# A change to a kernel

A Trainium2 kernel in raw Bass. Each change is traced through the code before it is run; then its result is given, and at the end why.

## The inputs

From the reference program:

~~~python
kernel_name = 'mk_xattn_seq_d4_seqx_r8_d173a5'
~~~

The reference program's inputs, by name, type and shape:

~~~text
x: float32 [4, 256, 256]
ctx_2048: float32 [4, 256, 256]
mask_BxS2_bf1: bool [4, 256]
mask_Bx1xSxS2_ff0: float32 [4, 1, 256, 256]
L0_xattn_Wq: float32 [256, 256]
L0_xattn_Wk: float32 [256, 256]
L0_xattn_Wv: float32 [256, 256]
L0_xattn_Wo: float32 [256, 256]
L0_xattn_ln_gamma: float32 [256]
L0_xattn_ln_beta: float32 [256]
L0_xattn_gate: float32 [1]
L1_xattn_ln1_w: float32 [256]
L1_xattn_ln1_b: float32 [256]
L1_xattn_ln2_w: float32 [256]
L1_xattn_ln2_b: float32 [256]
L1_xattn_maa_x: float32 [256]
L1_xattn_maa_w: float32 [256]
L1_xattn_maa_k: float32 [256]
L1_xattn_maa_v: float32 [256]
L1_xattn_maa_r: float32 [256]
L1_xattn_maa_g: float32 [256]
L1_xattn_maa_w1: float32 [256, 160]
L1_xattn_maa_w2: float32 [5, 32, 256]
L1_xattn_time_decay: float32 [256]
L1_xattn_decay_w1: float32 [256, 64]
L1_xattn_decay_w2: float32 [64, 256]
L1_xattn_faaaa: float32 [32, 8, 1]
L1_xattn_Wr: float32 [256, 256]
L1_xattn_Wk: float32 [256, 256]
L1_xattn_Wv: float32 [256, 256]
L1_xattn_Wg: float32 [256, 256]
L1_xattn_Wo: float32 [256, 256]
L1_xattn_gn_w: float32 [256]
L1_xattn_gn_b: float32 [256]
L1_xattn_fmaa_k: float32 [256]
L1_xattn_fmaa_r: float32 [256]
L1_xattn_fWk: float32 [256, 256]
L1_xattn_fWr: float32 [256, 256]
L1_xattn_fWv: float32 [256, 256]
L2_xattn_Wq: float32 [256, 256]
L2_xattn_bq: float32 [256]
L2_xattn_Wk: float32 [256, 64]
L2_xattn_bk: float32 [64]
L2_xattn_Wv: float32 [256, 64]
L2_xattn_bv: float32 [64]
L2_xattn_Wo: float32 [256, 256]
L2_xattn_bo: float32 [256]
L2_xattn_gamma: float32 [256]
L2_xattn_beta: float32 [256]
L3_xattn_ln1_scale: float32 [256]
L3_xattn_ln1_offset: float32 [256]
L3_xattn_wq1: float32 [256, 2048]
L3_xattn_bq1: float32 [2048]
L3_xattn_wk1: float32 [256, 2048]
L3_xattn_bk1: float32 [2048]
L3_xattn_wv1: float32 [256, 2048]
L3_xattn_bv1: float32 [2048]
L3_xattn_wo1: float32 [2048, 256]
L3_xattn_bo1: float32 [256]
L3_xattn_bias_k1: float32 [1, 1, 16, 128]
L3_xattn_bias_v1: float32 [1, 1, 16, 128]
L3_xattn_ln2_scale: float32 [256]
L3_xattn_ln2_offset: float32 [256]
L3_xattn_wq2: float32 [256, 2048]
L3_xattn_bq2: float32 [2048]
L3_xattn_wk2: float32 [256, 2048]
L3_xattn_bk2: float32 [2048]
L3_xattn_wv2: float32 [256, 2048]
L3_xattn_bv2: float32 [2048]
L3_xattn_wo2: float32 [2048, 256]
L3_xattn_bo2: float32 [256]
L3_xattn_bias_k2: float32 [1, 1, 16, 128]
L3_xattn_bias_v2: float32 [1, 1, 16, 128]
L3_xattn_ln_mlp_scale: float32 [256]
L3_xattn_ln_mlp_offset: float32 [256]
L3_xattn_w_fc1: float32 [256, 1024]
L3_xattn_b_fc1: float32 [1024]
L3_xattn_w_fc2: float32 [1024, 256]
L3_xattn_b_fc2: float32 [256]
~~~

## The kernel

This version passes the check below. Parts that the changes do not touch are left out, as marked.

~~~python
from contextlib import ExitStack
import numpy as np
import concourse.bass as bass
from concourse import mybir
ALU = mybir.AluOpType
ACT = mybir.ActivationFunctionType
AX_X = mybir.AxisListType.X
F32 = mybir.dt.float32
BF16 = mybir.dt.bfloat16
U8 = mybir.dt.uint8
P = 128
B, S, C = 4, 256, 256
N = B * S
TQ = S // P
KC = C // P
# ... lines 16 to 20 left out
HEADS1, DIM1, MIX, DMIX, DDEC = 32, 8, 5, 32, 64
# ... lines 22 to 25 left out
BF16_ONES = float(np.array([0x3f803f80], np.uint32).view(np.float32)[0])
# ... lines 27 to 36 left out
class Chain:
    def __init__(self, eng, sem):
        self.eng, self.sem, self.n = eng, sem, 0
    def link(self, ins):
        self.n += 1
        ins.then_inc(self.sem, 1)
        self.eng.wait_ge(self.sem, self.n)
def build(nc, d, out):
    with ExitStack() as ctx:
        def sb(name, shape, dt=F32):
            return ctx.enter_context(nc.sbuf_tensor(name, shape, dt))
# ... lines 48 to 50 left out
            return ctx.enter_context(nc.semaphore(name))
        J0, J1, S0, S1 = (bank(n) for n in ("J0", "J1", "S0", "S1"))
        TT, OO = (ctx.enter_context(nc.psum_tensor(n, [P, 1024], F32)) for n in ("TT", "OO"))
        T0, T1, O0, O1 = TT[:, 0:512], TT[:, 512:1024], OO[:, 0:512], OO[:, 512:1024]
# ... lines 55 to 61 stand in the diff
        ctxT = sb("ctxT", [P, KC, N])
        weights_a = sb("weights_a", [P, 4 * 4096 + HEADS3])
        early = sb("early", [P, 4 * 4096 + HEADS3])
        km0 = sb("km0", [P, 16 * S])
# ... lines 66 to 84 left out
        WEIGHTS = ["L0_q", "L0_k", "L0_v", "L0_o", "L1_r", "L1_k", "L1_v", "L1_g", "L1_o", "L1_fk", "L1_fr",
# ... lines 86 to 165 left out
        QK = sb("QK", [P, 2, 2, 260])
# ... lines 167 to 196 left out
        def take_variance(dve, chain, eps, rstd, var_ready):
# ... lines 198 to 200 left out
            dve.tensor_scalar(rstd[:, :, :], moments[:, :, 1:2], eps, None, ALU.add).then_inc(var_ready, 1)
# ... lines 202 to 214 left out
        def step(name):
            if name not in steps:
                steps[name] = sem(name)
            return steps[name]
# ... lines 219 to 246 left out
        def project(pe, bank_, weight, moving, n_out, done_sem):
# ... lines 248 to 251 left out
            if done_sem is not None:
                mm.then_inc(done_sem, 1)
        def project_tokens(pe, bank_, src, weight, n, done_sem):
            for t in range(TQ):
                for k in range(KC):
                    mm = pe.matmul(bank_[:, t * S:t * S + n], src[:, k, t * P:(t + 1) * P], weight(k),
                                   start=(k == 0), stop=(k == KC - 1))
            mm.then_inc(done_sem, 1)
# ... lines 260 to 303 left out
        def front_act(layer, act, b, bank_x, bank_a):
# ... lines 305 to 309 left out
            if layer in (0, 2):
                act.activation(hT[:, :, 0:S], two(bank_x), ACT.Copy).then_inc(hT_ready, 1)
# ... lines 312 to 336 left out
        def fetch_q(dve, a, g, h):
            scale = float(DIM3) ** -0.5
            dve.wait_ge(qk_done, g + 1)
            dve.tensor_scalar(QK[:, h % 2, 0, 0:S], J0[:, 0:S], head_cols(f"bq{a + 1}")[:, h:h + 1],
                              scale, ALU.add, ALU.mult).then_inc(q_ready, 1)
        def bias_rows_pool(pool, a):
            pool.memset(dm, 0.0).then_inc(dm_ready, 1)
            pool.wait_ge(dm_ready, 3 * a + 1)
            pool.tensor_tensor(dm[:, 0:HEADS3 * 33 - 32:33], head_cols(f"bias_v{a + 1}"), head_cols(f"bv{a + 1}"),
                               ALU.subtract).then_inc(dm_ready, 1)
# ... lines 347 to 355 left out
        def bias_rows_act(act, a, bank_):
            act.wait_ge(v17_done, a + 1)
            act.activation(v17[a], bank_[:, 0:C], ACT.Copy).then_inc(v17_ready, 1)
# ... lines 359 to 440 left out
        def split0(eng, n, ready, done_sem, turn, step_sem, at):
            eng.wait_ge(ready, turn)
            exact, rest, parts = exact0[n], rest0[n], parts0[n]
            eng.tensor_tensor(rest, exact, parts[:, 0, :], ALU.subtract).then_inc(step_sem, 1)
            eng.wait_ge(step_sem, at + 1)
            eng.tensor_copy(parts[:, 1, :], rest).then_inc(step_sem, 1)
            eng.wait_ge(step_sem, at + 2)
            eng.tensor_tensor(parts[:, 2, :], rest, parts[:, 1, :], ALU.subtract).then_inc(done_sem, 1)
# ... lines 449 to 479 left out
        def stacked_first():
            def pe_program(pe):
# ... lines 482 to 556 left out
                pe.wait_ge(loaded["ident"], 16)
# ... lines 558 to 632 left out
            def act_program(act):
                def fetch_x(b, bank_):
# ... lines 635 to 637 left out
                    act.activation(hT[:, :, 0:S], two(bank_), ACT.Copy).then_inc(h0_ready, 1)
# ... lines 639 to 646 left out
                def fetch_keys(b, bank_):
# ... lines 648 to 652 left out
                    act.activation(parts0["k"][:, 0, :], bank_[:, :], ACT.Copy).then_inc(keys0_ready, 1)
# ... lines 654 to 668 left out
                def fetch_maxima(m):
# ... lines 670 to 672 left out
                    act.activation(max_rows0, O1[0:PARTS * HEADS_AT, 0:S], ACT.Copy).then_inc(max0_rows_ready, 1)
                    act.wait_ge(max0_rows_ready, m + 1)
                    act.dma_start(q_rows0[m % 4][ROWS0:ROWS0 + PARTS, 1, :, :], max_rows0).then_inc(max0_landed, 16)
                def copy_od(n):
# ... lines 677 to 679 left out
                    act.activation(QT[:, :, :], two(J1), ACT.Copy).then_inc(od0_copied, 1)
                def fetch_on(n):
# ... lines 682 to 684 left out
                    act.activation(OT[:, n % 2, :], J0[:, 0:S], ACT.Copy).then_inc(ot0_ready, 1)
# ... lines 686 to 723 left out
            def pool_program(pool):
# ... lines 725 to 739 left out
                def split_maxima(m):
# ... lines 741 to 747 left out
                    for a in range(PARTS - 1):
# ... lines 749 to 753 left out
                        if a == 0:
                            pool.tensor_tensor(max_work0, max_work0, part, ALU.subtract).then_inc(max0_step, 1)
                            pool.wait_ge(max0_step, at + 4)
                    pool.tensor_tensor(max_split0[:, :, 2 * HEADS_AT:], max_work0,
                                       max_split0[:, :, HEADS_AT:2 * HEADS_AT], ALU.subtract).then_inc(max0_split, 1)
# ... lines 759 to 777 left out
            def dve_program(dve):
# ... lines 779 to 816 left out
                def add_out(b):
                    dve.wait_ge(out0_done, b + 1)
                    x_b = x_of(b).rearrange("p t c -> p (t c)")
                    dve.scalar_tensor_tensor(out=x_b, in0=J0[:, :], scalar=gate[:, 1:2], in1=x_b,
                                             op0=ALU.mult, op1=ALU.add).then_inc(x0_added, 1)
# ... lines 822 to 830 left out
                dve.tensor_scalar(mask0, mask_bytes, 1.0, BIG, ALU.subtract, ALU.mult).then_inc(mask_ready, 1)
                dve.tensor_scalar(mask0T, mask_bytesT, 1.0, BIG, ALU.subtract, ALU.mult).then_inc(mask_ready, 1)
                dve.wait_ge(mask_ready, 2)
                dve.tensor_scalar(mask0, mask0, 2.0, None, ALU.mult).then_inc(mask_ready, 1)
                dve.tensor_scalar(mask0T, mask0T, 2.0, None, ALU.mult).then_inc(mask_ready, 1)
# ... lines 836 to 872 left out
        UNITS = B * HEADS3
# ... lines 874 to 878 left out
        def project_ahead(pe, bank_, u):
            a, b, t, quarter, h, pair = unit(u)
# ... lines 881 to 889 left out
        def copy_ahead(act, bank_, u):
# ... lines 891 to 894 left out
            if h is None:
                act.activation(ahead_out[:, u % 2, :], bank_[:, :], ACT.Copy).then_inc(ahead_copied, 1)
# ... lines 897 to 899 left out
        def store_ahead(sp, u):
            a, b, t, quarter, h, pair = unit(u)
# ... lines 902 to 951 left out
        def split_into(pool, exact, parts, rest_, n, at, done_sem):
            pool.tensor_tensor(rest_[0:n, :], exact[0:n, :], parts[0][0:n, :], ALU.subtract).then_inc(split_step, 1)
# ... lines 954 to 1056 left out
        def stacked_attention():
# ... lines 1058 to 1217 left out
            def act_program(act):
# ... lines 1219 to 1229 left out
                def fetch_maxima(m):
# ... lines 1231 to 1233 left out
                    act.activation(max_rows, J0[0:PARTS * SLOTS2, 0:S], ACT.Copy).then_inc(max_rows_ready, 1)
                    act.wait_ge(max_rows_ready, m + 1)
                    act.dma_start(q_rows[m // 2 % 2][72:72 + PARTS, m % 2, :, :], max_rows).then_inc(max_landed, 16)
                def copy_od(n):
# ... lines 1238 to 1240 left out
                    act.activation(QT[:, :, :], two(J1), ACT.Copy).then_inc(od_copied, 1)
                def fetch_on(n, bank_):
# ... lines 1243 to 1245 left out
                    act.activation(OT[:, n % 2, :], bank_[:, 0:S], ACT.Copy).then_inc(ot2_ready, 1)
                def fetch_x2(b):
                    act.wait_ge(x2_flipped, b)
                    act.activation(hT[:, :, 0:S], two(J0), ACT.Copy).then_inc(h2_ready, 1)
# ... lines 1250 to 1277 left out
            def pool_program(pool):
                def split_maxima(m):
# ... lines 1280 to 1284 left out
                    pool.tensor_scalar(max_work, src, -1.0, 0.0, ALU.mult, ALU.add).then_inc(max_work_step, 1)
                    pool.wait_ge(max_work_step, at + 1)
                    for a in range(PARTS - 1):
# ... lines 1288 to 1292 left out
                        if a == 0:
                            pool.tensor_tensor(max_work, max_work, part, ALU.subtract).then_inc(max_work_step, 1)
                            pool.wait_ge(max_work_step, at + 4)
                    pool.tensor_tensor(max_split[:, :, 2 * SLOTS2:], max_work, max_split[:, :, SLOTS2:2 * SLOTS2],
                                       ALU.subtract).then_inc(max_split_ready, 1)
                def add_mask(at):
                    b, kt = at // CHUNKS2 // 2, chunk_order[at % CHUNKS2][0]
                    both = shifted[at % 2].rearrange("p (a n) -> p a n", a=4)
                    pool.wait_ge(copied2, act_halves(2 * at + 1))
                    pool.tensor_tensor(both, both, mask2T[:, b * TQ + kt, :].unsqueeze(1).to_broadcast([P, 4, S]),
                                       ALU.add).then_inc(summed2, 1)
                def scale_out(b):
# ... lines 1305 to 1307 left out
                    pool.tensor_tensor(xn[:, :, :], xn[:, :, :], gamma, ALU.mult).then_inc(gamma_step, 1)
                    pool.wait_ge(gamma_step, b + 1)
                    pool.tensor_tensor(x_of(b), xn[:, :, :], beta, ALU.add).then_inc(scaled2, 1)
# ... lines 1311 to 1345 left out
            def dve_program(dve):
# ... lines 1347 to 1369 left out
                def fetch_values(b):
# ... lines 1371 to 1376 left out
                    for t in range(TQ):
                        for j in range(2):
                            ins = dve.tensor_tensor(v_pad[b % 2][:, t, :, j, 8 * j:8 * j + 8], src[:, t, :, j, :],
                                                    bias[:, :, j, :], ALU.add)
                    ins.then_inc(values2_ready, 1)
                def normalise(n, bank_):
# ... lines 1383 to 1389 left out
                    dve.tensor_tensor(On[:, 0, :].rearrange("p (a j d) -> p a j d", j=2, d=DIM2),
                                      od[:, :, 0:16].rearrange("p a (j d) -> p a j d", j=2),
                                      sums_.unsqueeze(3).to_broadcast([P, 16, 2, DIM2]), ALU.mult)\
                        .then_inc(on2_ready, 1)
                def add_out(b, bank_):
# ... lines 1395 to 1397 left out
                    dve.tensor_tensor(xn[:, :, :], two(bank_), x_of(b), ALU.add).then_inc(x2_added, 1)
                    dve.wait_ge(x2_added, b + 1)
                def add_bias():
                    bo = row("L2_xattn_bo").unsqueeze(1).to_broadcast([P, TQ, C])
                    chain.link(dve.tensor_tensor(xn[:, :, :], xn[:, :, :], bo, ALU.add))
# ... lines 1403 to 1439 left out
                add_out(B - 1, O0)
# ... lines 1441 to 1448 left out
        EACH = UNITS // B
        IN_SCAN = 8
        def rwkv_block():
# ... lines 1452 to 1456 left out
            exp_ready, decay_ready = step("exp_ready"), step("decay_ready")
            k_done, v_done, r_done, g_done = (step(f"rwkv_{n}_done") for n in "kvrg")
            k_ready, v_ready, r_ready, g_ready = (step(f"rwkv_{n}_ready") for n in "kvrg")
# ... lines 1460 to 1465 stand in the diff
            yg_ready, yg_flipped, ygT_ready = step("yg_ready"), step("yg_flipped"), step("ygT_ready")
            out_done, x_ready = step("out_done"), step("x_ready")
            xc_flipped, xc_ready, sxc_ready = step("xc_flipped"), step("xc_ready"), step("sxc_ready")
            xk2_ready, xr2_ready = step("xk2_ready"), step("xr2_ready")
            fk_done, fr_done, relu_ready = step("fk_done"), step("fr_done"), step("relu_ready")
            kk_ready, rr_ready, fv_done = step("kk_ready"), step("rr_ready"), step("fv_done")
# ... lines 1472 to 1477 left out
            def scratch(half, at, n=KC * S):
                return [km0[:, :], km1][half][:, at:at + n]
            def pair(v):
                return v.rearrange("p (a n) -> p a n", a=2)
# ... lines 1482 to 1488 stand in the diff
                return weights_a[:, i * 520:i * 520 + n]
            xcT = pair(late(0, KC * (S + 1)))
            sxc, xk2, xr2, relu, kk, rr, ygT = (pair(late(i)) for i in range(1, 8))
            xc = late(8).rearrange("p (t c) -> p t c", t=TQ)
            start = scratch(1, 3588, KC * DIM1).rearrange("p (a j) -> p a j", a=2)
# ... lines 1494 to 1498 left out
            ruk = pair(PT[:, 1, :])
            v_tok = V
            yv = probs[:, 0, 0:512]
            tmp = probs[:, 1, 0:512]
            yv3, tmp3 = (v.rearrange("p (h j) -> p h j", j=DIM1) for v in (yv, tmp))
# ... lines 1504 to 1506 left out
            mix_banks = [S0, S1, T1, O0, O1]
            gated_w, gated_b = xf[4], xf[0]
            spread_banks = [T0, J1]
            heads_tile = P // DIM1
            select = mask_b[:, :, :].rearrange("p t n -> p (t n)").bitcast(BF16)
            rest = aT[:, :, :].rearrange("p k n -> p (k n)")
            halves_of_on = On[:, :, :].rearrange("p t n -> p (t n)").bitcast(BF16)
            v_parts = [halves_of_on[:, 0:512], halves_of_on[:, 512:1024],
# ... lines 1515 to 1523 left out
            def pe_program(pe):
                pe.wait_ge(loaded["w1"], 16 * 17)
                pe.wait_ge(loaded["ahead"], 16)
                def flip_out():
                    flip(pe, T0, yv.rearrange("p (t c) -> p t c", t=TQ), yg_flipped)
                def project_out(turn):
                    pe.wait_ge(ygT_ready, turn)
                    project_tokens(pe, T0, ygT, lambda k: w["L1_o"][:, k, :], C, out_done)
# ... lines 1532 to 1540 left out
                def project_fr(turn):
                    pe.wait_ge(xr2_ready, turn)
                    pe.wait_ge(g_ready, 1)
                    if turn > 1:
                        pe.wait_ge(rr_ready, turn - 1)
                    project_tokens(pe, O0, xr2, lambda k: w["L1_fr"][:, k, :], C, fr_done)
                def project_fv(turn):
                    pe.wait_ge(kk_ready, turn)
                    project_tokens(pe, T1, kk, lambda k: w["L1_fv"][:, k, :], C, fv_done)
                def main(b, b_before, following, b_next):
                    u0 = b * EACH
                    def ahead_late(n):
                        u = u0 + 1 + IN_SCAN + n
                        if n >= 2:
                            pe.wait_ge(ahead_copied, u - 1)
                        project_ahead(pe, (S0, S1)[n % 2], u)
                    if b == B // 2:
                        pe.wait_ge(loaded["ahead_k1"], 16)
                    project_ahead(pe, O1, u0)
                    if b_before is not None:
# ... lines 1561 to 1568 left out
                    if b_before is not None:
# ... lines 1570 to 1582 left out
                    def spread(j):
                        if j >= 2:
                            pe.wait_ge(kv_ready, j - 1)
                        for n, part in enumerate(v_parts):
                            mm = pe.matmul(spread_banks[j % 2][:, :], select[:, j * P:(j + 1) * P], part,
                                           start=(n == 0), stop=(n == len(v_parts) - 1))
                        mm.then_inc(spread_done, 1)
                    pe.wait_ge(xv_ready, 1)
                    project(pe, J1, lambda k, o: w["L1_v"][:, k, o * P:(o + 1) * P], xf[2], KC, vT_done)
                    if b_before is not None:
                        flip_xc(1)
                    pe.wait_ge(xf_ready, 1)
                    for k in range(KC):
                        mm = pe.matmul(J0[0:DDEC, 0:S], dec1[:, k, :], xf[0][:, k, :], start=(k == 0), stop=(k == KC - 1))
                    mm.then_inc(dec1_done, 1)
                    pe.wait_ge(xf_ready, 2)
                    project(pe, S0, lambda k, o: w["L1_k"][:, k, o * P:(o + 1) * P], xf[1], KC, k_done)
# ... lines 1600 to 1604 left out
                    pe.wait_ge(xf_ready, 3)
                    project(pe, T1, lambda k, o: w["L1_r"][:, k, o * P:(o + 1) * P], xf[3], KC, r_done)
                    if b_before is None:
                        pe.wait_ge(select_ready, 1)
# ... lines 1609 to 1626 stand in the diff
                        if j == 1:
                            pe.wait_ge(ruk_ready, 1)
                            pe.wait_ge(k_ready, 1)
                            for t in range(TQ):
# ... lines 1631 to 1639 stand in the diff
                            if j == 2:
                                project_fr(1)
                            if j == 4:
                                project_fv(1)
                        if j == 5:
                            pe.wait_ge(v_ready, 1)
                            front_pe(following, pe, S1, None)
                        if j == 0:
                            pe.wait_ge(exp_ready, 1)
                        else:
                            pe.wait_ge(ahead_copied, u0 + 1 + j)
# ... lines 1651 to 1662 stand in the diff
                        ahead_late(2)
                        project_out(2)
                        ahead_late(3)
                        ahead_late(4)
                        flip_xc(2)
                        ahead_late(5)
                        project_fk(2)
                        project_fr(2)
# ... lines 1671 to 1677 stand in the diff
                def fetch_out(turn):
                    act.wait_ge(yg_flipped, turn)
                    act.activation(ygT, two(T0), ACT.Copy).then_inc(ygT_ready, 1)
                def fetch_xc(b, turn):
                    if turn > 1:
                        act.wait_ge(xr2_ready, turn - 1)
                    act.activation(xcT[:, :, 0:1], ctxT[:, :, bass.ds(b * S, 1)], ACT.Copy)
# ... lines 1685 to 1689 left out
                def square_relu(turn):
# ... lines 1691 to 1693 left out
                    act.activation(relu, two(T1), ACT.Relu).then_inc(relu_ready, 1)
                    act.wait_ge(relu_ready, turn)
                    act.activation(kk, relu, ACT.Square).then_inc(kk_ready, 1)
                def sigmoid_r(turn):
# ... lines 1698 to 1700 left out
                    act.activation(rr, two(O0), ACT.Sigmoid).then_inc(rr_ready, 1)
                def fetch_fv(turn):
                    act.wait_ge(fv_done, turn)
                    act.wait_ge(kk_ready, turn)
                    act.activation(relu, two(T1), ACT.Copy).then_inc(fv_read, 1)
                def main(b, b_before, following, b_next):
                    u0 = b * EACH
                    def late(n):
                        copy_ahead(act, (S0, S1)[n % 2], u0 + 1 + IN_SCAN + n)
                    copy_ahead(act, O1, u0)
                    if b_before is not None:
                        fetch_out(1)
                    act.wait_ge(lora_done, 1)
# ... lines 1714 to 1719 stand in the diff
                    act.wait_ge(rest_ready, 1)
                    act.activation(v_parts[1], rest, ACT.Copy).then_inc(split, 1)
                    if b_before is not None:
                        fetch_xc(b_before, 1)
                    act.wait_ge(k_done, 1)
                    act.activation(kT, two(S0), ACT.Copy).then_inc(k_ready, 1)
                    act.wait_ge(rest_ready, 2)
                    act.activation(v_parts[2], rest, ACT.Copy).then_inc(v_parts_ready, 1)
# ... lines 1728 to 1731 left out
                    ins.then_inc(exp_ready, 1)
                    act.wait_ge(exp_ready, 1)
                    act.activation(wT, wT, ACT.Exp, scale=-1.0).then_inc(decay_ready, 1)
# ... lines 1735 to 1740 stand in the diff
                        act.activation(state[j % 2][:, :, 0:1], start[:, :, j:j + 1], ACT.Copy)\
                            .then_inc(start_ready, 1)
                    first_state(0)
                    first_state(1)
                    act.wait_ge(v_done, 1)
                    act.activation(v_tok[:, :, :], two(S1), ACT.Copy).then_inc(v_ready, 1)
                    first_state(2)
                    act.wait_ge(g_done, 1)
                    act.activation(silu_g, two(O0), ACT.Silu).then_inc(g_ready, 1)
                    copy_ahead(act, J0, u0 + 1)
# ... lines 1751 to 1756 stand in the diff
                        if b_before is not None:
                            if j == 3:
                                square_relu(1)
                            if j == 4:
                                sigmoid_r(1)
# ... lines 1762 to 1767 stand in the diff
                    copy_ahead(act, J0, u0 + 8)
                    if following == 2:
                        keys2_act(act, J1, 0, 1)
# ... lines 1771 to 1787 left out
                    else:
                        for n in range(2, EACH - 1 - IN_SCAN):
                            late(n)
                runs(act, "act", main)
            def pool_program(pool):
# ... lines 1793 to 1798 left out
                for k in range(KC):
                    ins = pool.tensor_scalar(bq_scaled[:, k:k + 1], col("bq_by_step", k), DIM2 ** -0.5, 0.0,
                                             ALU.mult, ALU.add)
                ins.then_inc(bq_ready, 1)
                for j in range(DIM1):
                    ins = pool.tensor_copy(
                        select[:, j * P:(j + 1) * P].rearrange("p (h i) -> p h i", i=DIM1),
                        ident[:, j:P:DIM1].unsqueeze(2).to_broadcast([P, heads_tile, DIM1]))
# ... lines 1807 to 1809 left out
                def finish_tail(b, turn):
                    pool.wait_ge(rr_ready, turn)
                    pool.wait_ge(fv_read, turn)
                    pool.tensor_tensor(relu, relu, rr, ALU.mult).then_inc(tail_step, 1)
                    pool.wait_ge(tail_step, turn)
                    pool.tensor_tensor(x_of(b), x_of(b), relu, ALU.add).then_inc(tail_done, 1)
                def main(b, b_before, following, b_next):
# ... lines 1817 to 1820 left out
                    if b_before is not None:
                        root_of_tail(1)
                    for n, f in enumerate(ORDER[1:4]):
                        pool.wait_ge(mix_ready, n + 1)
                        pool.tensor_tensor(xf[f], mixed[(n + 1) % 2], hT[:, :, 1:S + 1], ALU.add)\
                            .then_inc(xf_ready, 1)
                    pool.wait_ge(g_ready, 1)
                    pool.tensor_tensor(gated_w, silu_g, row("L1_xattn_gn_w").unsqueeze(1).to_broadcast([P, TQ, C]),
                                       ALU.mult)
                    pool.tensor_tensor(gated_b, silu_g, row("L1_xattn_gn_b").unsqueeze(1).to_broadcast([P, TQ, C]),
                                       ALU.mult).then_inc(gates_ready, 1)
                    pool.wait_ge(v_ready, 1)
                    pool.wait_ge(bonus_ready, 1)
                    pool.tensor_tensor(tmp3, v_tok[:, :, :].rearrange("p t (h j) -> p (t h) j", j=DIM1),
                                       bonus.unsqueeze(2).to_broadcast([P, TQ * HEADS1, DIM1]), ALU.mult)\
                        .then_inc(bonus_times_v, 1)
                    if b_before is not None:
                        finish_tail(b_before, 1)
# ... lines 1839 to 1844 left out
            def dve_program(dve):
                dve.wait_ge(loaded["ctxT"], 32)
                def main(b, b_before, following, b_next):
                    chain = Chain(dve, dve_chain)
                    def add_out(b, turn):
                        dve.wait_ge(out_done, turn)
                        dve.tensor_tensor(x_of(b), two(T0), x_of(b), ALU.add).then_inc(x_ready, 1)
# ... lines 1852 to 1857 left out
                    def mix_channels(turn):
# ... lines 1859 to 1861 left out
                        dve.tensor_tensor(sxc, xcT[:, :, 0:S], xcT[:, :, 1:S + 1], ALU.subtract)\
                            .then_inc(sxc_ready, 1)
                        dve.wait_ge(sxc_ready, turn)
                        for n, dst, ready in (("k", xk2, xk2_ready), ("r", xr2, xr2_ready)):
                            for k in range(KC):
                                ins = dve.scalar_tensor_tensor(out=dst[:, k, :], in0=sxc[:, k, :],
                                                               scalar=col("L1_xattn_fmaa_" + n, k),
                                                               in1=xcT[:, k, 1:S + 1], op0=ALU.mult, op1=ALU.add)
                            ins.then_inc(ready, 1)
                    dve.tensor_tensor(sx[:, :, :], hT[:, :, 0:S], hT[:, :, 1:S + 1], ALU.subtract).then_inc(sx_ready, 1)
                    dve.wait_ge(sx_ready, 1)
                    for k in range(KC):
                        ins = dve.scalar_tensor_tensor(out=xxx[:, k, :], in0=sx[:, k, :], scalar=col("L1_xattn_maa_x", k),
                                                       in1=hT[:, k, 1:S + 1], op0=ALU.mult, op1=ALU.add)
# ... lines 1876 to 1878 left out
                    if b_before is not None:
                        add_out(b_before, 1)
                    def mix(n, f):
# ... lines 1882 to 1886 left out
                        for k in range(KC):
                            ins = dve.scalar_tensor_tensor(out=mixed[n % 2][:, k, :],
                                                           in0=mix_banks[f][:, k * S:(k + 1) * S],
                                                           scalar=col("L1_xattn_maa_" + "wkvrg"[f], k),
                                                           in1=sx[:, k, :], op0=ALU.add, op1=ALU.mult)
                        if n in (1, 2, 3):
                            ins.then_inc(mix_ready, 1)
                        else:
                            chain.link(ins)
                            dve.tensor_tensor(xf[f], mixed[n % 2], hT[:, :, 1:S + 1], ALU.add)\
                                .then_inc(xv_ready if n == 0 else xg_ready, 1)
                    mix(0, ORDER[0])
                    mix(1, ORDER[1])
                    if b_before is not None:
# ... lines 1901 to 1913 stand in the diff
                            dve.wait_ge(state_ready, j - 1)
                        dve.tensor_tensor(kv[j % 2], kT, two(spread_banks[j % 2]), ALU.mult).then_inc(kv_ready, 1)
                    dve.wait_ge(k_ready, 1)
                    times_k(0)
                    dve.wait_ge(r_ready, 1)
                    dve.wait_ge(decay_ready, 1)
                    for k in range(KC):
                        ins = dve.scalar_tensor_tensor(out=ruk[:, k, :], in0=rT[:, k, :], scalar=col("L1_xattn_faaaa", k),
                                                       in1=kT[:, k, :], op0=ALU.mult, op1=ALU.mult)
                    ins.then_inc(ruk_ready, 1)
                    for j in range(DIM1):
                        dve.wait_ge(kv_ready, j + 1)
                        dve.wait_ge(start_ready, j + 1)
                        if j >= 2:
                            dve.wait_ge(read_ready, j - 1)
                        for half in range(KC):
                            ins = dve.tensor_tensor_scan(state[j % 2][:, half, 1:S + 1], wT[:, half, :],
                                                         kv[j % 2][:, half, :], start[:, half, j:j + 1],
                                                         ALU.mult, ALU.add)
                        ins.then_inc(state_ready, 1)
# ... lines 1934 to 1945 stand in the diff
                                                        op0=ALU.mult, op1=ALU.add))
                    chain.link(dve.tensor_tensor(tmp, yv, yv, ALU.mult))
                    chain.link(dve.tensor_reduce(var, tmp3, AX_X, ALU.add))
                    dve.tensor_scalar(var, var, 1.0 / DIM1, EPS, ALU.mult, ALU.add).then_inc(gvar_ready, 1)
                    dve.wait_ge(groot_ready, 1)
                    chain.link(dve.reciprocal(root, root))
                    chain.link(dve.tensor_tensor(mean, root, root, ALU.mult))
                    chain.link(dve.tensor_tensor(mean, mean, var, ALU.mult))
                    chain.link(dve.tensor_scalar(mean, mean, -0.5, 1.5, ALU.mult, ALU.add))
                    chain.link(dve.tensor_tensor(root, root, mean, ALU.mult))
                    wide_rstd = root.unsqueeze(2).to_broadcast([P, TQ * HEADS1, DIM1])
                    chain.link(dve.tensor_tensor(yv3, yv3, wide_rstd, ALU.mult))
                    y_t = yv.rearrange("p (t c) -> p t c", t=TQ)
                    dve.wait_ge(gates_ready, 1)
                    chain.link(dve.tensor_tensor(y_t, y_t, gated_w, ALU.mult))
                    dve.tensor_tensor(y_t, y_t, gated_b, ALU.add).then_inc(yg_ready, 1)
# ... lines 1962 to 2001 left out
        def wide_stream():
            avT = km0[:, 0:2 * S].rearrange("p (i n) -> p i n", i=2)
            P_ = [probs[:, i, :].rearrange("p (q n) -> p q n", q=TQ) for i in (0, 1)]
            L_ = [[S0, S1], [O0, O1]]
# ... lines 2006 to 2009 left out
            def pe_program(pe):
                def logits(n):
# ... lines 2012 to 2019 left out
                    for qt in range(TQ):
                        mm = pe.matmul(L_[n % 2][qt][:, 0:T], QK[:, n % 2, 0, qt * P:(qt + 1) * P],
# ... lines 2022 to 2099 left out
            def act_program(act):
# ... lines 2101 to 2109 left out
                def fetch_turned(n):
# ... lines 2111 to 2113 left out
                    act.activation(PT[:, n % 2, :], T0[:, :], ACT.Copy).then_inc(pt3_ready, 1)
# ... lines 2115 to 2122 left out
                for n in range(ITEMS3):
# ... lines 2124 to 2131 left out
                    if h == HEADS3 - 1:
                        act.wait_ge(weights3_flipped, g + 1)
                        act.activation(w17, J0[:, 0:S], ACT.Copy).then_inc(w17_ready, 1)
# ... lines 2135 to 2155 left out
            def dve_program(dve):
# ... lines 2157 to 2173 left out
                def fetch_query(n):
                    g, a, h = of(n)
                    dve.wait_ge(q3_done, n - AHEAD + 1)
                    dve.tensor_scalar(QK[:, n % 2, 0, 0:S], J0[:, 0:S], head_cols(f"bq{a + 1}")[:, h:h + 1],
                                      float(DIM3) ** -0.5, ALU.add, ALU.mult).then_inc(q3_ready, 1)
# ... lines 2179 to 2222 left out
        def mlp():
# ... lines 2224 to 2282 left out
            def dve_program(dve):
# ... lines 2284 to 2290 left out
                def add_bias(b):
                    bias = row("L3_xattn_b_fc2").unsqueeze(1).to_broadcast([P, TQ, C])
                    dve.tensor_tensor(x_of(b), x_of(b), bias, ALU.add).then_inc(bias5_added, 1)
                normalise(1)
                add_bias(0)
                for b in range(B):
# ... lines 2297 to 2302 left out
                    dve.tensor_tensor(x_of(b), two(outs[b % 2]), x_of(b), ALU.add).then_inc(mlp_out, 1)
# ... lines 2304 to 2313 left out
        def _(sp):
            def load(dst, name, group, src=None):
                sp.dma_start(dst, d[name] if src is None else src).then_inc(loaded[group], 16)
# ... lines 2317 to 2356 left out
            for i in range(len(programs["pe"]) - 1):
# ... lines 2358 to 2360 left out
                elif i == 1:
                    load(ahead_k[1], "wk2", "ahead_k1", split_k(d["L3_xattn_wk2"]))
                    load(mask2, "mask2", "w2", d["mask2"].rearrange("(t p) s -> p t s", p=P))
                    for b in range(B):
                        for n in range(EACH):
                            if b == B - 1 and n == 1 + IN_SCAN + 2:
# ... lines 2367 to 2370 left out
                            store_ahead(sp, b * EACH + n)
# ... lines 2372 to 2400 left out
def kernel(**inputs):
    import concourse.bacc as bacc
    from concourse.bass_utils import run_bass_kernel_spmd
    a = {k: np.ascontiguousarray(v) for k, v in inputs.items()}
    def t(name):
        return np.ascontiguousarray(a[name].T)
# ... lines 2407 to 2411 left out
    arrays = {
        "x": a["x"].reshape(N, C),
        "ctx": a["ctx_2048"].reshape(N, C),
        "ctxT": np.ascontiguousarray(a["ctx_2048"].reshape(N, C).T),
        "state0": np.ascontiguousarray(a["ctx_2048"][:, 2:2 + DIM1].reshape(B, KC, P, DIM1)
                                       .transpose(2, 0, 1, 3)).reshape(P, B, KC * DIM1),
        "mask0": a["mask_BxS2_bf1"].reshape(N).view(np.uint8),
        "mask0T": np.ascontiguousarray(a["mask_BxS2_bf1"].reshape(B * TQ, P).T).view(np.uint8),
# ... lines 2420 to 2426 stand in the diff
        "L1_fv": t("L1_xattn_fWv"),
        "L1_w1": a["L1_xattn_maa_w1"], "L1_w2": a["L1_xattn_maa_w2"].reshape(MIX * DMIX, C),
        "L1_dec1": a["L1_xattn_decay_w1"], "L1_dec2": a["L1_xattn_decay_w2"],
# ... lines 2430 to 2437 left out
    a["bk_by_dim"] = np.resize(a["L2_xattn_bk"].reshape(KV2, DIM2).T, C)
    arrays["cols"] = np.concatenate(
        [a[n].reshape(KC, P).T for n in COLS] + [a["L3_xattn_" + n].reshape(HEADS3, P).T for n in HEAD_COLS]
        + [a["L3_xattn_b_fc1"].reshape(FF // P, P).T], axis=1)
    arrays["rows"] = np.stack([np.resize(a[n], C) for n in ROWS])
    arrays = {k: np.ascontiguousarray(v) for k, v in arrays.items()}
    nc = bacc.Bacc("TRN2", target_bir_lowering=False, num_devices=1)
    dram = {k: nc.dram_tensor("in_" + k, v.shape, mybir.dt.from_np(v.dtype), kind="ExternalInput").ap()
# ... lines 2446 to 2450 left out
~~~

## The check

Each version is built for the chip and then run in the instruction-level simulator with its race detector on. The run must end, and the outputs must be finite and agree with the reference within bounds. A version can fail by a data race, a semaphore race, a deadlock, NaN or inf, wrong values, a read of memory that it has not written, or a refusal by the build. The simulator fills memory that was never written with NaN and refuses most reads of bytes that still belong to an earlier tile. The race detector takes semaphore waits and drains, with what follows from them, as order. Queue order serves between TensorE's matmuls and transposes, except in the row-tile case below; on another engine it does not order a compute instruction's write after an earlier compute instruction's read, whatever the distance. It also counts as data races, when nothing orders them, two engines on one PSUM bank and 32-partition quadrant, reads included; two matmuls from different row tiles of one tiling mode into one bank and quadrant; and two Pool instructions in which different Q7 cores both read or both write the same 16 partitions, the cores being counted from each operand's start partition. A wait on an engine's compute instruction covers its earlier compute instructions. Most reads of SBUF or PSUM bytes last written under another tensor's name are refused, padding included.

## Change 1, to the kernel above

~~~diff
--- before.py
+++ after.py
@@ -55,7 +55,7 @@
         def two(x):
             return x[:, :].rearrange("p (a n) -> p a n", a=2)
         ident = sb("ident", [P, P])
-        head8 = sb("head8", [P, P // DIM1])
+        head8 = sb("head8", [P, 32])
         cols = sb("cols", [P, N_COLS])
         rows = sb("rows", [P, len(ROWS), C])
         x_tok = sb("x_tok", [P, B * TQ, C])
@@ -1460,6 +1460,7 @@
             spread_done, kv_ready, start_ready = step("spread_done"), step("kv_ready"), step("start_ready")
             start_here, split, rest_ready = step("start_here"), step("split"), step("rest_ready")
             vT_done, v_parts_ready = step("vT_done"), step("v_parts_ready")
+            v_kept, y_copied, y_turned = step("v_kept"), step("y_copied"), step("y_turned")
             state_ready, read_ready, y_done = step("state_ready"), step("read_ready"), step("y_done")
             ruk_ready, bonus_done, bonus_ready = step("ruk_ready"), step("bonus_done"), step("bonus_ready")
             bonus_times_v = step("bonus_times_v")
@@ -1482,7 +1483,9 @@
             xf = [pair(scratch(0, i * 512)) for i in range(MIX)]
             rT, kT, wT = (pair(scratch(0, 512 * i)) for i in (5, 6, 7))
             kv = [pair(scratch(1, 512 * i)) for i in (0, 1)]
-            read = [pair(scratch(1, 512 * i)) for i in (2, 3)]
+            read = [pair(scratch(1, 512 * i)) for i in (2, 3)] + [xf[1], xf[3]]
+            yT = xf[2]
+            v_channels = pair(QK[:, :, :, :].rearrange("p a b n -> p (a b n)")[:, 256:768])
             state = [scratch(1, 2048 + 514 * i, 514).rearrange("p (a n) -> p a n", a=2) for i in (0, 1)]
             silu_g = scratch(1, 3076).rearrange("p (t c) -> p t c", t=TQ)
             def late(i, n=KC * S):
@@ -1609,18 +1612,29 @@
                     pe.wait_ge(v_parts_ready, 1)
                     spread(0)
                     spread(1)
-                    project_tokens(pe, S1, xf[2], lambda k: w["L1_v"][:, k, :], C, v_done)
+                    pe.wait_ge(v_kept, 1)
+                    for t in range(TQ):
+                        for k in range(KC):
+                            mm = pe.transpose(S1[:, t * S + k * P:t * S + (k + 1) * P],
+                                              v_channels[:, k, t * P:(t + 1) * P], ident[:, :])
+                    mm.then_inc(v_done, 1)
                     pe.wait_ge(xg_ready, 1)
                     project_tokens(pe, O0, xf[4], lambda k: w["L1_g"][:, k, :], C, g_done)
-                    def gather(j):
-                        pe.wait_ge(read_ready, j + 1)
+                    def gather(both):
+                        pe.wait_ge(read_ready, 2 * both + 2)
+                        if both == 2:
+                            pe.wait_ge(y_copied, 1)
+                        for n in range(4):
+                            mm = pe.matmul(O1[32 * n:32 * n + 32, both % 2 * S:(both % 2 + 1) * S], head8[:, :],
+                                           read[(2 * both + n // 2) % 4][:, n % 2, :], start=True, stop=True)
+                        mm.then_inc(y_done, 1)
+                    def turn_y(n, bank_):
+                        pe.wait_ge(y_copied, n + 1)
                         for t in range(TQ):
-                            for half in range(KC):
-                                at = t * C + half * P
-                                y = O1[:, at:at + P].rearrange("p (h j) -> p h j", j=DIM1)[:, :, j]
-                                mm = pe.matmul(y, read[j % 2][:, half, t * P:(t + 1) * P], head8[:, :],
-                                               start=True, stop=True)
-                        mm.then_inc(y_done, 1)
+                            for both in range(2):
+                                mm = pe.transpose(bank_[:, t * S + both * P:t * S + (both + 1) * P],
+                                                  yT[:, both, t * P:(t + 1) * P], ident[:, :])
+                        mm.then_inc(y_turned, 1)
                     for j in range(DIM1):
                         if j + 2 < DIM1:
                             spread(j + 2)
@@ -1631,9 +1645,14 @@
                                 for half in range(KC):
                                     at = t * HEADS1 + half * heads_tile
                                     mm = pe.matmul(S0[:, at:at + heads_tile], ruk[:, half, t * P:(t + 1) * P],
-                                                   head8[:, :], start=True, stop=True)
+                                                   head8[:, 0:heads_tile], start=True, stop=True)
                             mm.then_inc(bonus_done, 1)
-                        gather(j)
+                        if j % 2 == 1:
+                            gather(j // 2)
+                        if j == 6:
+                            if b_before is not None:
+                                pe.wait_ge(rr_ready, 1)
+                            turn_y(0, O0)
                         if b_before is not None:
                             if j == 0:
                                 project_fk(1)
@@ -1651,12 +1670,13 @@
                         project_ahead(pe, J0, u0 + 1 + j)
                     pe.wait_ge(bonus_ready, 1)
                     pe.wait_ge(hT_ready, 1)
+                    ahead_late(0)
+                    turn_y(1, O1)
                     if following == 2:
                         pe.wait_ge(loaded["w2"], 16 * 5)
                         keys2_pe(pe, J1, 0)
                         pe.wait_ge(ahead_copied, u0 + 1 + IN_SCAN)
                         queries2_pe(pe, J0)
-                        ahead_late(0)
                         ahead_late(1)
                         pe.wait_ge(yg_ready, 1)
                         flip_out()
@@ -1671,7 +1691,7 @@
                         ahead_late(6)
                         project_fv(2)
                     else:
-                        for n in range(EACH - 1 - IN_SCAN):
+                        for n in range(1, EACH - 1 - IN_SCAN):
                             ahead_late(n)
                 runs(pe, "pe", main)
             def act_program(act):
@@ -1714,6 +1734,7 @@
                     act.activation(lora, J0[:, 0:S], ACT.Tanh)
                     act.activation(lora_last, J0[0:DMIX, S:2 * S], ACT.Tanh).then_inc(lora_ready, 1)
                     act.wait_ge(vT_done, 1)
+                    act.activation(v_channels, two(J1), ACT.Copy).then_inc(v_kept, 1)
                     act.activation(v_parts[0], J1[:, :], ACT.Copy).then_inc(split, 1)
                     act.wait_ge(dec1_done, 1)
                     act.activation(decay_in, J0[0:DDEC, 0:S], ACT.Tanh).then_inc(dec1_ready, 1)
@@ -1735,6 +1756,11 @@
                     act.wait_ge(r_done, 1)
                     act.activation(rT, two(T1), ACT.Copy).then_inc(r_ready, 1)
                     act.wait_ge(start_here, 1)
+                    def keep_y(n):
+                        act.wait_ge(y_done, 2 * n + 2)
+                        if n == 1:
+                            act.wait_ge(y_turned, 1)
+                        act.activation(yT, two(O1), ACT.Copy).then_inc(y_copied, 1)
                     def first_state(j):
                         if j >= 2:
                             act.wait_ge(read_ready, j - 1)
@@ -1751,6 +1777,8 @@
                     for j in range(3, DIM1):
                         first_state(j)
                         copy_ahead(act, J0, u0 + j - 1)
+                        if j == 4:
+                            keep_y(0)
                         if j == 3:
                             act.wait_ge(bonus_done, 1)
                             act.activation(bonus, S0[:, 0:TQ * HEADS1], ACT.Copy).then_inc(bonus_ready, 1)
@@ -1762,6 +1790,7 @@
                             if j == 6:
                                 fetch_fv(1)
                     copy_ahead(act, J0, u0 + 7)
+                    keep_y(1)
                     act.wait_ge(xf_ready, 3)
                     act.wait_ge(xg_ready, 1)
                     front_act(following, act, b_next, S1, None)
@@ -1901,13 +1930,17 @@
                         normalise_xc(b_before, 1)
                     mix(2, ORDER[2])
                     dve.wait_ge(split, 1)
-                    dve.tensor_tensor(rest, J1[:, :], v_parts[0], ALU.subtract).then_inc(rest_ready, 1)
+                    dve.wait_ge(v_kept, 1)
+                    dve.tensor_tensor(rest, v_channels.rearrange("p a n -> p (a n)"), v_parts[0], ALU.subtract)\
+                        .then_inc(rest_ready, 1)
                     mix(3, ORDER[3])
                     dve.wait_ge(split, 2)
                     dve.tensor_tensor(rest, rest, v_parts[1], ALU.subtract).then_inc(rest_ready, 1)
                     mix(4, ORDER[4])
                     if b_before is not None:
                         mix_channels(1)
+                    def four(v, t):
+                        return v[:, t * C:(t + 1) * C].rearrange("p (a h j) -> p a h j", a=2, j=DIM1)
                     def times_k(j):
                         dve.wait_ge(spread_done, j + 1)
                         if j >= 2:
@@ -1934,12 +1967,18 @@
                         if j + 1 < DIM1:
                             times_k(j + 1)
                         dve.wait_ge(state_ready, j + 1)
-                        if j >= 2:
-                            dve.wait_ge(y_done, j - 1)
-                        dve.tensor_tensor(read[j % 2], rT, state[j % 2][:, :, 0:S], ALU.mult).then_inc(read_ready, 1)
+                        if j >= 4:
+                            dve.wait_ge(y_done, (j - 4) // 2 + 1)
+                        dve.tensor_tensor(read[j % 4], rT, state[j % 2][:, :, 0:S], ALU.mult).then_inc(read_ready, 1)
                     dve.wait_ge(bonus_times_v, 1)
-                    dve.wait_ge(y_done, DIM1)
-                    chain.link(dve.tensor_tensor(yv, O1[:, :], tmp, ALU.add))
+                    for n, bank_ in enumerate((O0, O1)):
+                        dve.wait_ge(y_turned, n + 1)
+                        for t in range(TQ):
+                            ins = dve.tensor_tensor(
+                                four(yv, t)[:, :, :, 4 * n:4 * n + 4],
+                                bank_[:, t * S:(t + 1) * S].rearrange("p (j a h) -> p a h j", j=4, a=2)[:, :, 0:heads_tile, :],
+                                four(tmp, t)[:, :, :, 4 * n:4 * n + 4], ALU.add)
+                    chain.link(ins)
                     chain.link(dve.tensor_reduce(mean, yv3, AX_X, ALU.add))
                     wide_mean = mean.unsqueeze(2).to_broadcast([P, TQ * HEADS1, DIM1])
                     chain.link(dve.scalar_tensor_tensor(out=yv3, in0=wide_mean, scalar=-1.0 / DIM1, in1=yv3,
@@ -2420,7 +2459,7 @@
         "mask2": a["mask_Bx1xSxS2_ff0"].reshape(N, S),
         "L0_xattn_gate": a["L0_xattn_gate"],
         "ident": np.eye(P, dtype=np.float32),
-        "head8": np.repeat(np.eye(P // 8, dtype=np.float32), 8, axis=0),
+        "head8": np.repeat(np.eye(P // 8, 32, dtype=np.float32), 8, axis=0),
         "L0_q": by_half(t("L0_xattn_Wq")), "L0_k": by_half(t("L0_xattn_Wk")), "L0_v": t("L0_xattn_Wv"), "L0_o": t("L0_xattn_Wo"),
         "L1_r": t("L1_xattn_Wr"), "L1_k": t("L1_xattn_Wk"), "L1_v": t("L1_xattn_Wv"), "L1_g": t("L1_xattn_Wg"),
         "L1_o": t("L1_xattn_Wo"), "L1_fk": t("L1_xattn_fWk"), "L1_fr": t("L1_xattn_fWr"),
~~~

### Trace

1. Hunks, in order.
 - `head8` grows from [P,16] to [P,32], 64 more bytes per partition.
 - New semaphores are `v_kept`, `y_copied` and `y_turned`.
 - `read` becomes four slots, the last two being `xf[1]` and `xf[3]`; `yT = xf[2]`; `v_channels` is QK elements 256..767.
 - PE: v reaches S1 by four transposes. `gather(both)` writes four 32-partition groups of O1. `turn_y` transposes `yT` into O0 or O1. The bonus uses `head8[:, 0:heads_tile]`.
 - PE tail: `ahead_late(0)` moves ahead of the branch, then `turn_y(1, O1)`; the else loop starts at 1.
 - ACT: a copy into `v_channels`, and `keep_y(0)` and `keep_y(1)`.
 - DVE: `rest` comes from `v_channels`; there are new `y_done` counts; `yv` is summed from O0 and O1.
 - Host: `np.eye(16, 32)` repeated 8 times gives [128,32].

2. v path. ACT waits `vT_done`, copies J1 to `v_channels` (inc `v_kept`), then to `v_parts[0]`. PE waits `v_kept, 1` before transposing. `v_channels[:, k, t*P:(t+1)*P]` is [128 channels, 128 tokens]. Its transpose lands at S1 column t*256 + k*128, which is the token-major layout that `two(S1)` copies to `v_tok`. Is S1 still being read by the mix? PE has waited `xf_ready, 2`, and that pool add follows the mix of bank 1. Closed.
 DVE waits `v_kept, 1` before reading `v_channels`. J1 is overwritten by `spread(1)` only after `v_parts_ready`, which ACT raises after both J1 reads. QK holds 1040 floats, so 768 is in range. The other users of QK here, the third `v_parts` entry perhaps, are left out.

3. Does the reuse of `xf` slots race? `read[2] = xf[1]` is written by DVE at j=2. PE's reader is the k projection: `k_done` to ACT's `k_ready`, on which DVE waits before `times_k(0)`. `xf[3]` feeds r: `r_done`, then `r_ready`, waited before the loop. `xf[2]` now feeds only the vT projection, and ACT passed `vT_done` before writing `yT`. The gates use `xf[4]` and `xf[0]`, which are disjoint. Closed on printed lines; the destinations of `keys2_act` are left out.

4. Ring of four. `gather(0)` reads slots 0,1 after `read_ready` 2; `gather(1)` slots 2,3 after 4; `gather(2)` slots 0,1 after 6; `gather(3)` slots 2,3 after 8. DVE at j=4,5 waits `y_done` 1, and at j=6,7 waits 2, from `(j - 4) // 2 + 1`. Each overwrite follows the gather that read the slot.

5. Matmul legality. `head8` is [128,32] stationary, the moving operand [128,256], the output [32,256] at partition 0, 32, 64 or 96. K is 128 for all four, so there is a single row tile. The Trainium skill's TensorE page allows output starts at 0/32/64/96 as column tiles, and its PSUM page clears `has_written` per bank and quadrant, so one group does not disturb another's data. `start=True` always overwrites; nothing accumulates. Transposes are fp32, so the pairing warning for narrow elements does not apply. Whether the builder derives position 96 by itself is not shown.
 Are rows 16..31 of each group unwritten? No: the zero columns of `head8` write zeros there, so `keep_y` reads 128 written partitions. Both column halves are written before it, since it waits `y_done` 2 or 4.

6. Index map. For group n, j = 2*both + n//2 and half = n%2; the slot is (2*both + n//2) % 4 = j % 4. The O1 partition is 32n + h = 64*(j%2) + 32*half + h, and the column block is both%2. After `turn_y` the column is t*256 + (both%2)*128 + 64*(j%2) + 32*half + h = t*256 + 64*(j%4) + 32*half + h. The read `"p (j a h) -> p a h j", j=4, a=2` has strides 64, 32 and 1, then h is cut to 16. The destination `four(yv, t)` is channel half*128 + h*8 + j, sliced 4n..4n+3. All three operands are [128,2,16,4], three free dimensions. One PSUM input (`bank_`) and one SBUF input (`tmp`) respect the PSUM page's limit of one PSUM input on VectorE. Values agree.

7. Waits by hand, first half. ACT before the loop does `first_state(0..2)` and copies u0+1. At j=3 it runs `first_state(3)` (`read_ready` 2), copies u0+2, then takes the bonus from PE's j=1. PE j=2 then passes `ahead_copied` u0+3. PE j=3: `spread(5)` needs `kv_ready` 4, from DVE's j=2; `gather(1)` needs `read_ready` 4, and DVE j=3 needs `start_ready` 4 and `spread_done` 5 (PE j=2). ACT j=4: `first_state(4)`, copy u0+3, then `keep_y(0)` waits `y_done` 2. `gather(1)` depends on no later ACT instruction. No cycle.

8. Second half. PE j=3 ends after ACT copies u0+3, which precedes `keep_y(0)`. PE j=5: `gather(2)` needs `read_ready` 6; DVE j=5 needs `first_state(5)`, after `keep_y(0)`; `y_copied` 1 is already raised. PE j=6: `turn_y(0, O0)` needs `y_copied` 1 and, with a tail, `rr_ready` 1 from ACT's j=4, whose `project_fr(1)` was issued at PE j=2. PE j=7: `gather(3)`, then its ahead unit waits for the copy of u0+7, which ACT makes before `keep_y(1)`. `keep_y(1)` needs `y_done` 4 and `y_turned` 1, both earlier on PE. PE's `hT_ready` comes from `front_act` after `keep_y(1)`; `turn_y(1)` stands after that wait. Closes.

9. Bank conflicts. O1: `gather(0)` follows DVE's mix through `read_ready`. ACT's `keep_y(0)` read ends before `gather(2)` (`y_copied` 1). `keep_y(1)` ends before `turn_y(1)`, through `y_copied` 2; DVE reads after `y_turned` 2. O0: silu precedes `keep_y(0)` on ACT, so `y_copied` 1 covers it; sigmoid is covered by `rr_ready`. `project_fr(2)` waits `xr2_ready` 2, from DVE after its O0 reads. The `yT` overwrite waits `y_turned` 1.

10. DVE's four unlinked adds write disjoint parts of `yv`; the final `chain.link(ins)` waits on the last, which covers the earlier three. The earlier reader of `yv`, `flip_out` for the batch before, is ordered by `out_done` in `add_out`.

11. Moved `ahead_late(0)`: S0's last printed reader is the bonus copy, and PE waits `bonus_ready` first. The unit order u0+8, u0+9 is unchanged, and ACT's later `late(0)` only finds its data sooner. The queries2 wait for u0+9 copies concerns units up to u0+8 only, so it does not depend on `late(0)`. Inner lines of `project_ahead` are left out.

12. Forecast: no printed line gives a fault. The riskiest new access is `gather(2)` writing O1 under ACT's `keep_y(0)`, closed by `pe.wait_ge(y_copied, 1)`. Remaining doubt lies in the unseen users of QK and of the `xf` slots, and in the builder's treatment of output partition 96. A pass is expected.

Verdict before the run: it passes the check (chance of passing: 77 in 100).

### Result

The version passed the check. It also gave the right result on a Trainium2 chip.

## Why change 1 passed

A near version failed with a data race:

~~~text
PsumBankConflict: PSUM bank conflict (core 0): DVE READ(J1) and the earlier Activation READ(J1) both use PSUM bank 1, partitions 0-31, and nothing orders them: the earlier instruction is Activation instruction #133 and engine DVE is only synchronized with Activation instructions through #132.
Prior Instruction I-10583 : ACT Activation out=[dt.float32@QK_set+256:[[1040, 128], [1, 512]]] in=[dt.float32@J1_set:[[512, 128], [1, 512]], 0, 1, 0] func=ActivationFunctionType.Copy  update:S[stage_28]++1
[cut]
~~~

From that version to this one:

~~~diff
--- before.py
+++ after.py
@@ -1735,6 +1735,6 @@
                     act.activation(lora_last, J0[0:DMIX, S:2 * S], ACT.Tanh).then_inc(lora_ready, 1)
                     act.wait_ge(vT_done, 1)
+                    act.activation(v_channels, two(J1), ACT.Copy).then_inc(v_kept, 1)
                     act.activation(v_parts[0], J1[:, :], ACT.Copy).then_inc(split, 1)
-                    act.activation(v_channels, two(J1), ACT.Copy).then_inc(v_kept, 1)
                     act.wait_ge(dec1_done, 1)
                     act.activation(decay_in, J0[0:DDEC, 0:S], ACT.Tanh).then_inc(dec1_ready, 1)
@@ -1931,5 +1931,7 @@
                     mix(2, ORDER[2])
                     dve.wait_ge(split, 1)
-                    dve.tensor_tensor(rest, J1[:, :], v_parts[0], ALU.subtract).then_inc(rest_ready, 1)
+                    dve.wait_ge(v_kept, 1)
+                    dve.tensor_tensor(rest, v_channels.rearrange("p a n -> p (a n)"), v_parts[0], ALU.subtract)\
+                        .then_inc(rest_ready, 1)
                     mix(3, ORDER[3])
                     dve.wait_ge(split, 2)
~~~

The place that could most easily have broken is bank J1, which ACT reads twice: once into `v_channels` (inc `v_kept`) and once into `v_parts[0]` (inc `split`). In the near version the `v_channels` copy came after the `split` copy, and DVE, having waited only `split, 1`, read `J1[:, :]` itself for `rest`. That wait covers ACT up to the `v_parts[0]` copy, #132 in the message; the copy into `QK_set+256` is #133, so nothing ordered DVE's read of J1 against ACT's.

The rule is the check's and the PSUM page's: two engines on one bank and 32-partition quadrant conflict, two reads included. The PSUM page measured ScalarE-read with VectorE-read raising the error on trn2.

This version is protected twice. The `v_channels` copy now precedes the `split` copy, so a wait on `split` covers both. And DVE no longer touches J1 for `rest`: it reads `v_channels` after `dve.wait_ge(v_kept, 1)`. The next writer of J1, `spread(1)`, is held by `pe.wait_ge(v_parts_ready, 1)`, raised later on ACT than both reads.

In the kernel before the change DVE also read J1 after `split, 1`, but ACT's only printed read of J1 between `vT_done` and that read was the `v_parts[0]` copy, which that wait covers.

The trace in hindsight. The forecast was right. Step 2 decided it: `v_kept` before DVE's read of `v_channels`, and J1 overwritten only after `v_parts_ready`. It did not name the ACT-against-DVE read conflict that the near version met.

In step 6 the strides "64, 32 and 1" belong to j, a and h in that order; the shape and mapping recount correctly.



Steps 2 and 3 rested on left-out lines for QK's other users and for `keys2_act`, step 11 on those inside `project_ahead`. Step 5's doubt about output partition 96 is settled by the pass and, for the chip, by the right result there.

To carry over. When a copy out of a PSUM bank is added beside another engine's read of that bank, check that the other engine's wait covers the added copy too, since two reads of one bank and quadrant conflict.
